# A change to a kernel

A Trainium2 kernel in Tile. Each change is traced through the code before it is run; then its result is given, and at the end why.

## The inputs

From the reference program:

~~~python
kernel_name = 'mk_gps_d2_gnn_r16_a85ec9'
~~~

The reference program's inputs, by name, type and shape:

~~~text
x: float32 [3125, 256]
src: int32 [100000]
dst: int32 [100000]
L0_gnn_W: float32 [256, 256]
L0_gnn_b: float32 [256]
L0_gnn_bn_w: float32 [256]
L0_gnn_bn_b: float32 [256]
L0_mix_Wq: float32 [4, 256, 256]
L0_mix_Wk: float32 [4, 256, 256]
L0_mix_Wv: float32 [4, 256, 256]
L0_mix_Wo: float32 [4, 256, 256]
L0_mix_bo: float32 [4, 256]
L0_mix_ln1_g: float32 [4, 256]
L0_mix_ln1_b: float32 [4, 256]
L0_mix_W1: float32 [4, 256, 1024]
L0_mix_b1: float32 [4, 1024]
L0_mix_W2: float32 [4, 1024, 256]
L0_mix_b2: float32 [4, 256]
L0_mix_ln2_g: float32 [4, 256]
L0_mix_ln2_b: float32 [4, 256]
L0_ffn_W_gat: float32 [256, 16]
L0_ffn_att_src: float32 [4, 4]
L0_ffn_att_dst: float32 [4, 4]
L0_ffn_b_gat: float32 [16]
L0_ffn_ln_gamma: float32 [16]
L0_ffn_ln_beta: float32 [16]
L0_ffn_W1: float32 [4, 256, 512]
L0_ffn_b1: float32 [4, 512]
L0_ffn_W2: float32 [4, 512, 256]
L0_ffn_b2: float32 [4, 256]
L0_ffn_edge_index: int32 [2, 65536]
L1_gnn_W1a: float32 [256, 512]
L1_gnn_b1a: float32 [512]
L1_gnn_W1b: float32 [512, 512]
L1_gnn_b1b: float32 [512]
L1_gnn_W2a: float32 [512, 512]
L1_gnn_b2a: float32 [512]
L1_gnn_W2b: float32 [512, 256]
L1_gnn_b2b: float32 [256]
L1_gnn_eps1: float32 []
L1_gnn_eps2: float32 []
L1_mix_Wqkv: float32 [1536, 256]
L1_mix_Wout: float32 [256, 512]
L1_mix_bout: float32 [256]
L1_ffn_gamma: float32 [256]
L1_ffn_beta: float32 [256]
L1_ffn_Wr: float32 [256, 8]
L1_ffn_br: float32 [8]
L1_ffn_W1: float32 [8, 256, 512]
L1_ffn_b1: float32 [8, 512]
L1_ffn_W2: float32 [8, 512, 256]
L1_ffn_b2: float32 [8, 256]
~~~

## The kernel

This version passes the check below. Parts that the changes do not touch are left out, as marked.

~~~python
from contextlib import ExitStack
import concourse.bass as bass
import concourse.tile as tile
from concourse import mybir
from concourse.masks import make_identity
from concourse._compat import with_exitstack
F32 = mybir.dt.float32
BF16 = mybir.dt.bfloat16
I32 = mybir.dt.int32
AF = mybir.ActivationFunctionType
OP = mybir.AluOpType
AX = mybir.AxisListType
PSUM = bass.MemoryType.PSUM
DRAM = bass.MemoryType.DRAM
P = 128
N = 3125
D = 256
NT = 25
# ... lines 19 to 24 stand in the diff
EPS = 1e-5
WIN = 4
CHUNK = 8
CLR = 3052
BEFORE = 1024.0
BAD = 16777216.0
MASKED = -1.0e30
def rows_of(t):
    return P if t < NT - 1 else LAST
def tiles_of(g):
    return list(range(4 * g, min(4 * g + 4, NT)))
def cols_of(g):
    return min(512, N - 512 * g)
_FM = [("gnn_b", 2), ("bn_w", 2), ("bn_b", 2), ("ln1_g", 8), ("ln1_b", 8), ("ln2_g", 8), ("ln2_b", 8),
       ("mix_b1", 32), ("f0_b1", 16), ("b1a", 4), ("b2a", 4), ("gamma", 2), ("beta", 2), ("f1_b1", 32)]
_BC = [("att_src", 16), ("att_dst", 16), ("b_gat", 16), ("ln_gamma", 16), ("ln_beta", 16), ("eps1", 1), ("eps2", 1)]
def _offsets(spec):
    at, out = 0, {}
    for name, n in spec:
        out[name] = (at, n)
        at += n
    return out, at
FM, NFM = _offsets(_FM)
BC, NBC = _offsets(_BC)
@with_exitstack
def tile_gps(ctx: ExitStack, tc: tile.TileContext, a, out):
    nc = tc.nc
    V, S, G, T = nc.vector, nc.scalar, nc.gpsimd, nc.tensor
    const = ctx.enter_context(tc.tile_pool(name="const", bufs=1))
    small = ctx.enter_context(tc.tile_pool(name="small", bufs=2))
    work = ctx.enter_context(tc.tile_pool(name="work", bufs=2))
    dram = ctx.enter_context(tc.tile_pool(name="dram", bufs=1, space=DRAM))
    def ctile(shape, name, dt=F32):
        return const.tile(shape, dt, name=name, tag=name)
    ident = ctile([P, P], "ident")
# ... lines 60 to 64 left out
    fm = ctile([P, NFM], "fm")
    nc.sync.dma_start(fm, a["fm"])
    bc = ctile([P, NBC], "bc")
    nc.sync.dma_start(bc, a["bc"])
    def fcol(name, i):
        at = FM[name][0] + i
        return fm[:, at:at + 1]
    def bcast(name):
        at, n = BC[name]
        return bc[:, at:at + n]
    masks = {}
    for w in (32, 64):
        m = ctile([P, P], f"mask{w}")
        V.memset(m, 0.0)
        for i in range(P // w):
            V.memset(m[i * w:(i + 1) * w, i * w:(i + 1) * w], 1.0)
        masks[w] = m
    xs = ctile([P, NT, D], "xs")
    xn_d = dram.tile([N, D], F32, name="xn_d")
    xf_d = dram.tile([P, 2, N], F32, name="xf_d")
    AT = dram.tile([P * CLR * 25], F32, name="AT")
    C2 = dram.tile([P * CLR * 25], F32, name="C2")
    CT = dram.tile([NT, P, NT, P], F32, name="CT")
# ... lines 88 to 93 stand in the diff
        k = 1
        for s in shape:
            k *= s
        def t_(nm, dt=F32):
            return small.tile([P, k], dt, name=nm, tag=f"{nm}_{k}")
        v, h, y, z = t_("rs_v"), t_("rs_h", I32), t_("rs_y"), t_("rs_z")
        vv = v[:r]
        if len(shape) == 2:
            vv = vv.rearrange("p (a b) -> p a b", a=shape[0])
        V.tensor_scalar(vv, var, EPS, None, op0=OP.add)
        V.tensor_scalar(h[:r], v[:r].bitcast(I32), 1, None, op0=OP.logical_shift_right)
        V.tensor_scalar(y[:r].bitcast(I32), h[:r], -1.0, 1597463007.0, op0=OP.mult, op1=OP.add)
        for _ in range(3):
            V.scalar_tensor_tensor(z[:r], y[:r], -0.5, y[:r], op0=OP.mult, op1=OP.mult)
            V.tensor_tensor(z[:r], z[:r], v[:r], op=OP.mult)
            V.scalar_tensor_tensor(y[:r], z[:r], 1.5, y[:r], op0=OP.add, op1=OP.mult)
        return y
    def ln_stats(xaps, r):
        k = len(xaps)
        mv = small.tile([P, 4, 2], F32, name="ln_mv", tag="ln_mv")
        for j, x in enumerate(xaps):
            st = small.tile([P, 6], F32, name="ln_st", tag="ln_st", bufs=4)
            V.bn_stats(st[:r], x)
            V.bn_aggr(mv[:r, j, :], st[:r])
        rstd = rsqrt(mv[:r, :k, 1], r, [k])
        nmr = small.tile([P, 4], F32, name="ln_nmr", tag="ln_nmr")
        V.scalar_tensor_tensor(nmr[:r, :k], mv[:r, :k, 0], -1.0, rstd[:r, :k], op0=OP.mult, op1=OP.mult)
        return rstd, nmr
    def normed(outs, xaps, r):
        rstd, nmr = ln_stats(xaps, r)
        for j, (o, x) in enumerate(zip(outs, xaps)):
            V.tensor_scalar(o, x, rstd[:r, j:j + 1], nmr[:r, j:j + 1], op0=OP.mult, op1=OP.add)
# ... lines 126 to 135 stand in the diff
                S.activation(outT[:, c, :n], p[:, :n], AF.Identity, scale=g[c], bias=b[c])
            elif c:
                S.activation(outT[:, c, :n], p[:, :n], AF.Copy)
            else:
                V.tensor_copy(outT[:, c, :n], p[:, :n])
    def load_rows(dst, src, g, eng=None):
        eng = eng or nc.sync
        ts = tiles_of(g)
        if len(ts) == 4:
            eng.dma_start(dst, src[512 * g:512 * (g + 1), :].rearrange("(t p) d -> p t d", p=P))
        else:
            eng.dma_start(dst[:LAST, 0, :], src[512 * g:N, :])
    def store_rows(dst, src, g):
        ts = tiles_of(g)
        if len(ts) == 4:
            nc.sync.dma_start(dst[512 * g:512 * (g + 1), :].rearrange("(t p) d -> p t d", p=P), src)
        else:
            nc.sync.dma_start(dst[512 * g:N, :], src[:LAST, 0, :])
    def add_bias(p, r, row):
        T.matmul(p, lhsT=ones_row[0:1, :r], rhs=row, start=False, stop=True)
    def experts_hidden(ps, pool, w1, xT, n, nhb, bias, bufs=10):
        hid = []
        for hb in range(nhb):
            ph = ps.tile([P, 512], F32, name="mm", tag="mm", bufs=2)
            for k in range(2):
                T.matmul(ph[:, :n], lhsT=w1[:, k, hb * P:(hb + 1) * P], rhs=xT[:, k, :n],
                         start=(k == 0), stop=(k == 1))
            h = pool.tile([P, 512], F32, name="hid", tag="hid", bufs=bufs)
            S.activation(h[:, :n], ph[:, :n], AF.Gelu, bias=bias[hb])
            hid.append(h)
        return hid
    def keys(ep, ps, src, dst, n_edges, by_src, tag):
        rows, rest = n_edges // P, n_edges % P
# ... lines 169 to 173 left out
        with tc.tile_pool(name=f"eload{tag}", bufs=1) as lp:
# ... lines 175 to 187 left out
            sf = lp.tile([P, nb, P], F32, name=f"sf{tag}", tag=f"sf{tag}")
# ... lines 189 to 204 left out
    def split_rows(r):
        return [(0, r)] if r % 16 == 0 else [(0, r - r % 16), (r - r % 16, r)]
    class Edges:
        after = mybir.DependencyInfo(mybir.DependencyClass.Sync, mybir.DependencyReason.DATA)
# ... lines 209 to 217 left out
        def prepare(self, wins):
# ... lines 219 to 225 left out
            for i, wi in enumerate(wins):
                if i % 2 == 0:
                    n = min(2, len(wins) - i) * WIN * P
                    at = wi * WIN * P
# ... lines 230 to 242 left out
            dump = self.dump
            sel = small.tile([P, CHUNK * WIN], F32, name="e_sel", tag="e_sel")
# ... lines 245 to 251 left out
        def scatter(self, wi, part=None):
# ... lines 253 to 255 left out
            val, idx, at = self.val, self.idx, wi * WIN
            first, last = wi == 0, wi == self.nwin - 1
            for j in range(WIN) if part is None else range(part * WIN // 2, (part + 1) * WIN // 2):
# ... lines 259 to 267 left out
                if not first and not (self.started and last):
                    for o in self.before:
                        tc.add_manual_dep(s.ins, o.ins.name, self.after, reason="the window before")
# ... lines 271 to 285 left out
    ep = edge_stack.enter_context(tc.tile_pool(name="ep", bufs=1))
    with ExitStack() as st:
        with tc.tile_pool(name="ps_keys", bufs=1, space=PSUM) as ps:
            key_a = keys(ep, ps, a["src"], a["dst"], E0, True, "a")
            key_b = keys(ep, ps, a["esrc"], a["edst"], E1, False, "b")
        mp = st.enter_context(tc.tile_pool(name="mix", bufs=1))
        mw = st.enter_context(tc.tile_pool(name="mixw", bufs=1))
        ps = st.enter_context(tc.tile_pool(name="ps_mix", bufs=1, space=PSUM))
        w_before = ep.tile([P, WIN, 512], BF16, name="w_before", tag="w_before")
        V.memset(w_before, 1.0)
        for j in range(WIN):
            G.affine_select(out=w_before[:, j, :], in_=w_before[:, j, :], compare_op=OP.is_ge, fill=BEFORE,
                            base=-j * P, pattern=[[1, 512]], channel_multiplier=-1)
        dump = ep.tile([P, CHUNK, WIN], F32, name="dump", tag="dump")
        G.iota(dump, pattern=[[0, CHUNK], [P, WIN]], base=NN, channel_multiplier=1,
               allow_small_or_imprecise_dtypes=True)
# ... lines 302 to 308 left out
        for g in range(NG):
            ts = tiles_of(g)
            r = rows_of(ts[-1])
            xg = work.tile([P, 4, D], F32, name="xg", tag="rows")
# ... lines 313 to 315 left out
        def layer_weights(l):
# ... lines 317 to 320 left out
            w1 = mw.tile([P, 2, 1024], F32, name="w1", tag="w1")
            nc.sync.dma_start(w1, a["mix_w1"][l])
            w2 = mw.tile([P, 8, D], F32, name="w2", tag="w2")
            nc.sync.dma_start(w2, a["mix_w2"][l])
            rows = mw.tile([1, 2 * D], F32, name="rows", tag="rows")
# ... lines 326 to 339 left out
        for l in range(LAYERS):
            wqkv, wo, w1, w2, rows = weights[l] if l in weights else layer_weights(l)
            kmax = mp.tile([P, D], F32, name="kmax", tag="kmax")
            for g in range(NG):
                ts = tiles_of(g)
                r = rows_of(ts[-1])
                nx = work_rows(len(ts), r)
                normed(nx, [xs[:r, t, :] for t in ts], r)
                hT = work.tile([P, 2, 512], F32, name="hT", tag="hT")
# ... lines 349 to 351 left out
                    pqk = ps.tile([P, 512], F32, name="mm", tag="mm", bufs=2)
# ... lines 353 to 371 left out
            pt = ps.tile([P, 512], F32, name="tr", tag="tr", bufs=2)
# ... lines 373 to 376 left out
            pb = ps.tile([P, 512], F32, name="tr", tag="tr", bufs=2)
# ... lines 378 to 410 left out
            for b in range(2):
                po = ps.tile([P, D], F32, name="o", tag="o", bufs=2)
                T.matmul(po, lhsT=ctxT[:, b, :], rhs=wo[:, b, :], start=True, stop=True)
                V.tensor_scalar(cw[:, b, :], po, ksum[:, b:b + 1], None, op0=OP.mult)
            for g in range(NG):
# ... lines 416 to 420 left out
                for j, t in enumerate(ts):
                    po = ps.tile([P, D], F32, name="o", tag="o", bufs=2)
# ... lines 423 to 427 left out
                nx = work_rows(len(ts), r)
                normed(nx, [xs[:r, t, :] for t in ts], r)
                hT = work.tile([P, 2, 512], F32, name="hT", tag="hT")
                transposed(ps, hT, nx, r, [fcol("ln2_g", 2 * l + c) for c in range(2)],
                           [fcol("ln2_b", 2 * l + c) for c in range(2)])
                hid = experts_hidden(ps, mp, w1, hT, n, 8, [fcol("mix_b1", 8 * l + i) for i in range(8)])
                for j, t in enumerate(ts):
                    po = ps.tile([P, D], F32, name="o", tag="o", bufs=2)
# ... lines 436 to 469 left out
    with ExitStack() as st:
        gp = st.enter_context(tc.tile_pool(name="gnn0", bufs=1))
# ... lines 472 to 479 left out
        with tc.tile_pool(name="ps_g0", bufs=1, space=PSUM) as ps:
# ... lines 481 to 484 left out
                        py = ps.tile([P, 512], F32, name="py", tag="py", bufs=2)
# ... lines 486 to 493 left out
            aggregate(ps, gp, xn, 2, ident, [[0, 1, 2], [3, 4, 5], [6]], done0)
        with tc.tile_pool(name="ps_g0b", bufs=1, space=PSUM) as ps:
            mv = small.tile([P, 2, 2], F32, name="bn_mv", tag="bn_mv")
            for hb in range(2):
                V.bn_aggr(mv[:, hb, :], stats[:, hb].rearrange("p g s -> p (g s)"))
            rstd = rsqrt(mv[:, :, 1], P, [2])
            sc = small.tile([P, 2], F32, name="bn_sc", tag="bn_sc")
            sh = small.tile([P, 2], F32, name="bn_sh", tag="bn_sh")
            wat, bat = FM["bn_w"][0], FM["bn_b"][0]
            V.tensor_tensor(sc, rstd, fm[:, wat:wat + 2], op=OP.mult)
            V.tensor_tensor(sh, mv[:, :, 0], sc, op=OP.mult)
            V.tensor_tensor(sh, fm[:, bat:bat + 2], sh, op=OP.subtract)
            for g in range(NG):
                ts = tiles_of(g)
                r, n = rows_of(ts[-1]), cols_of(g)
                xg = work.tile([P, 4, D], F32, name="xg", tag="rows")
                load_rows(xg, a["x"], g)
                V.tensor_tensor(xs[:r, ts[0]:ts[-1] + 1, :], xs[:r, ts[0]:ts[-1] + 1, :], xg[:r, :len(ts), :],
                                op=OP.add)
                for hb in range(2):
                    y = yT[:, hb, 512 * g:512 * g + n]
                    V.tensor_scalar(y, y, sc[:, hb:hb + 1], sh[:, hb:hb + 1], op0=OP.mult, op1=OP.add)
                for j, t in enumerate(ts):
                    p = ps.tile([P, D], F32, name="trb", tag="trb", bufs=4)
                    for hb in range(2):
                        T.transpose(p[:r, hb * P:(hb + 1) * P], yT[:, hb, t * P:t * P + r], ident)
# ... lines 520 to 562 stand in the diff
        V.memset(agg, 0.0)
        hg = fp.tile([P, NT, 16], F32, name="hg", tag="hg")
        V.memset(hg, 0.0)
        z = fp.tile([P, NT, 4], F32, name="z", tag="z")
        att = {nm: fp.tile([P, NT, 4], F32, name=nm, tag=nm) for nm in ("att_src", "att_dst")}
        as8 = fp.tile([P, NT, 4], F32, name="as8", tag="as8")
        big = fp.tile([P, 1], F32, name="big", tag="big")
        V.memset(big, -MASKED)
        def experts():
            for e in range(4):
                w1 = fp.tile([P, 2, 512], F32, name="f0w1", tag="f0w1", bufs=2)
                nc.sync.dma_start(w1, a["f0_w1"][:, :, 512 * e:512 * (e + 1)])
                w2 = fp.tile([P, 4, D], F32, name="f0w2", tag="f0w2", bufs=2)
                nc.sync.dma_start(w2, a["f0_w2"][:, 4 * e:4 * e + 4, :])
                for g in range(NG):
                    ts = tiles_of(g)
                    r, n = rows_of(ts[-1]), cols_of(g)
                    xg = fp.tile([P, 2, 512], F32, name="xfg", tag="xfg", bufs=2)
                    nc.sync.dma_start(xg[:, :, :n], xf_d[:, :, 512 * g:512 * g + n])
                    hid = experts_hidden(ps, fp, w1, xg, n, 4, [fcol("f0_b1", 4 * e + i) for i in range(4)], bufs=6)
                    yo = fp.tile([P, 4, D], F32, name="yo", tag="yo", bufs=2)
                    for j, t in enumerate(ts):
                        po = ps.tile([P, D], F32, name="o", tag="o", bufs=2)
                        for hb in range(4):
                            T.matmul(po[:r], lhsT=hid[hb][:, j * P:j * P + r], rhs=w2[:, hb, :],
# ... lines 588 to 593 left out
        with ExitStack() as st2:
# ... lines 595 to 599 left out
            for g in range(NG):
                ts = tiles_of(g)
                r = rows_of(ts[-1])
                nx = work_rows(len(ts), r)
                normed(nx, [xs[:r, t, :] for t in ts], r)
                hT = work.tile([P, 2, 512], F32, name="hT", tag="hT")
# ... lines 606 to 613 left out
            for nm in ("att_src", "att_dst"):
                tmp = ap.tile([P, NT, 16], F32, name="atmp", tag="atmp")
                V.tensor_tensor(tmp, hg, bcast(nm)[:, None, :].to_broadcast([P, NT, 16]), op=OP.mult)
                V.tensor_reduce(att[nm].rearrange("p t h -> p (t h)"), tmp.rearrange("p t (h e) -> p (t h) e", e=4),
                                axis=AX.X, op=OP.add)
            for g in range(NG):
                p = ps.tile([P, 512], F32, name="tr", tag="tr", bufs=2)
# ... lines 621 to 631 left out
            for g in range(NG):
                ts = tiles_of(g)
                for t in ts:
                    r = rows_of(t)
                    cnt = ap.tile([P, N], F32, name="cnt", tag="cnt", bufs=2)
# ... lines 637 to 646 left out
                    for k in range(NG):
                        ss = tiles_of(k)
                        q = rows_of(ss[-1])
                        p = ps.tile([P, 512], F32, name="tr", tag="tr", bufs=2)
                        for j, s in enumerate(ss):
                            T.transpose(p[:q, j * P:j * P + r], cnt[:r, s * P:s * P + q], ident[:r, :r])
                        cT = ap.tile([P, 4, P], F32, name="cT", tag="cT", bufs=3)
                        S.activation(cT[:q, :len(ss), :r],
                                     p.rearrange("p (t n) -> p t n", n=P)[:q, :len(ss), :r], AF.Copy)
                        for q0, q1 in split_rows(q):
                            nc.sync.dma_start(CT[t, q0:q1, ss[0]:ss[-1] + 1, :r], cT[q0:q1, :len(ss), :r])
                    if t % 2:
                        next(beside0, None)
                r, n = rows_of(ts[-1]), cols_of(g)
                zg, ad = z[:r, ts[0]:ts[-1] + 1, :], att["att_dst"][:r, ts[0]:ts[-1] + 1, :]
                m = small.tile([P, 4, 4], F32, name="gm", tag="gm")
                pq = small.tile([P, 4, 8], F32, name="pq", tag="pq")
                k = len(ts)
                V.tensor_tensor(zg, zg, ad, op=OP.add)
                V.scalar_tensor_tensor(m[:r, :k], zg, 0.2, zg, op0=OP.mult, op1=OP.max)
                V.tensor_tensor(pq[:r, :k, 0:4], ad, m[:r, :k], op=OP.subtract)
                V.scalar_tensor_tensor(pq[:r, :k, 4:8], ad, 0.2, m[:r, :k], op0=OP.mult, op1=OP.subtract)
                p = ps.tile([P, 512], F32, name="tr", tag="tr", bufs=2)
                for j in range(k):
                    T.transpose(p[:8, j * P:j * P + r], pq[:r, j, :], ident[:r, :r])
                pqT = ap.tile([8, 512], F32, name="pqT", tag="rowsT", bufs=2)
                S.activation(pqT[:, :n], p[:8, :n], AF.Copy)
                nc.sync.dma_start(pq_d[:, 512 * g:512 * g + n], pqT[:, :n])
# ... lines 675 to 680 stand in the diff
                V.tensor_copy(hgp[:, :, h, 5 * h:5 * h + 4], hg[:, :, 4 * h:4 * h + 4])
                V.memset(hgp[:, :, h, 5 * h + 4:5 * h + 5], 1.0)
            for g in range(NG):
                ts = tiles_of(g)
                n, nj, rt = cols_of(g), len(ts), rows_of(ts[-1])
                pq = ap.tile([P, 8, 512], F32, name="pqb", tag="pqb", bufs=2)
                nc.sync.dma_start(pq[:, :, :n], pq_d[:, 512 * g:512 * g + n].rearrange("(o k) n -> o k n", o=1)
                                  .to_broadcast([P, 8, n]))
                pa = ps.tile([P, 512], F32, name="pa", tag="pa", bufs=2)
                for c in range(5):
                    ct = ap.tile([P, 5, 4, P], F32, name="ct", tag="ct", bufs=3)
                    full = 5 if c < 4 else 4
                    for j, t in enumerate(ts):
                        nc.sync.dma_start(ct[:, :full, j, :rt], CT[t, :, 5 * c:5 * c + full, :rt])
                        if c == 4:
                            for q0, q1 in split_rows(LAST):
                                nc.sync.dma_start(ct[q0:q1, 4, j, :rt], CT[t, q0:q1, 24, :rt])
                    for i in range(5):
                        s = 5 * c + i
                        r = rows_of(s)
                        ex = ap.tile([P, 4, 512], F32, name="ex", tag="ex", bufs=3)
                        for h in range(4):
                            V.scalar_tensor_tensor(ex[:r, h, :n], pq[:r, 4 + h, :n], as8[:r, s, h:h + 1],
                                                   pq[:r, h, :n], op0=OP.add, op1=OP.max)
                            S.activation(ex[:r, h, :n], ex[:r, h, :n], AF.Exp, bias=att["att_src"][:r, s, h:h + 1])
# ... lines 706 to 713 left out
                num = ap.tile([20, 512], F32, name="num", tag="num", bufs=2)
                S.activation(num[:, :n], pa[:20, :n], AF.Copy)
                p = ps.tile([P, 512], F32, name="tr", tag="tr", bufs=2)
# ... lines 717 to 720 left out
                V.tensor_scalar(den[:rt, :nj], p5[:, :, :, 4], 1e-16, None, op0=OP.add)
                V.reciprocal(den[:rt, :nj], den[:rt, :nj])
                V.tensor_tensor(agg[:rt, ts[0]:ts[-1] + 1, :].rearrange("p t (h e) -> p t h e", e=4),
                                p5[:, :, :, 0:4], den[:rt, :nj, :, None].to_broadcast([rt, nj, 4, 4]), op=OP.mult)
            for _ in beside0:
                pass
        fp = st.enter_context(tc.tile_pool(name="ffn0b", bufs=1))
        rows = fp.tile([4, D], F32, name="f0rows", tag="f0rows")
        nc.sync.dma_start(rows, a["f0_rows"].rearrange("o (e d) -> (o e) d", d=D))
        def brow(nm):
            return bcast(nm)[:, None, :].to_broadcast([P, NT, 16])
        mean = fp.tile([P, NT], F32, name="g_mean", tag="g_mean")
        var = fp.tile([P, NT], F32, name="g_var", tag="g_var")
        sq = fp.tile([P, NT, 16], F32, name="g_sq", tag="g_sq")
        V.tensor_tensor(agg, agg, brow("b_gat"), op=OP.add)
        V.tensor_reduce(mean, agg, axis=AX.X, op=OP.add)
        V.tensor_scalar(mean, mean, 1.0 / 16, None, op0=OP.mult)
        V.tensor_tensor(agg, agg, mean[:, :, None].to_broadcast([P, NT, 16]), op=OP.subtract)
        V.tensor_tensor(sq, agg, agg, op=OP.mult)
        V.tensor_reduce(var, sq, axis=AX.X, op=OP.add)
        V.tensor_scalar(var, var, 1.0 / 16, None, op0=OP.mult)
        rstd = rsqrt(var, P, [NT])
        V.tensor_tensor(agg, agg, rstd[:, :, None].to_broadcast([P, NT, 16]), op=OP.mult)
        V.tensor_tensor(agg, agg, brow("ln_gamma"), op=OP.mult)
        V.tensor_tensor(agg, agg, brow("ln_beta"), op=OP.add)
# ... lines 746 to 752 stand in the diff
                y = fp.tile([P, 4, D], F32, name="y", tag="y", bufs=6)
                for q0, q1 in split_rows(r):
                    nc.sync.dma_start(y[q0:q1], y_d[t, q0:q1])
                p = ps.tile([P, P], F32, name="gT", tag="gT", bufs=2)
                T.transpose(p[:4, :r], gt[:r, t, :], ident[:r, :r])
                gT = fp.tile([4, P], F32, name="gTs", tag="gTs", bufs=2)
                S.activation(gT[:, :r], p[:4, :r], AF.Copy)
                po = ps.tile([P, D], F32, name="o", tag="o", bufs=3)
                T.matmul(po[:r], lhsT=gT[:, :r], rhs=rows, start=True, stop=True)
                V.tensor_tensor(xs[:r, t, :], xs[:r, t, :], po[:r], op=OP.add)
# ... lines 763 to 768 stand in the diff
        H = gp.tile([P, NT, 512], F32, name="H", tag="H")
        wd = gp.tile([P, 2, D], F32, name="wd", tag="wd")
        ids = {}
        for i in (1, 2):
            at = BC[f"eps{i}"][0]
            one = small.tile([P, 1], F32, name="one_eps", tag="one_eps")
            V.tensor_scalar(one, bc[:, at:at + 1], 1.0, None, op0=OP.add)
            ids[i] = gp.tile([P, P], F32, name=f"id{i}", tag=f"id{i}")
            V.tensor_scalar(ids[i], ident, one, None, op0=OP.mult)
        with ExitStack() as st2:
            xp = st2.enter_context(tc.tile_pool(name="l1x", bufs=1))
            xn = xp.tile([P, NT, D], F32, name="xn1", tag="xn1")
            with ExitStack() as st3:
                qp = st3.enter_context(tc.tile_pool(name="l1m", bufs=1))
                ps = st3.enter_context(tc.tile_pool(name="ps_l1m", bufs=1, space=PSUM))
                wkv = qp.tile([P, 2, 1024], F32, name="wkv", tag="wkv")
                nc.sync.dma_start(wkv, a["l1_wkv"])
                wq = qp.tile([P, 4, D], F32, name="wq", tag="wq")
                nc.sync.dma_start(wq, a["l1_wq"])
                wout = qp.tile([P, 4, D], F32, name="wout", tag="wout")
                nc.sync.dma_start(wout, a["l1_wout"])
                pd = ps.tile([P, 512], F32, name="dots", tag="dots")
                for g in range(NG):
                    ts = tiles_of(g)
                    r = rows_of(ts[-1])
                    nx = [xn[:r, t, :] for t in ts]
# ... lines 795 to 837 left out
            with ExitStack() as st3:
                qp = st3.enter_context(tc.tile_pool(name="l1a", bufs=1))
# ... lines 840 to 847 left out
                def done1(i, g, fb, p, n):
# ... lines 849 to 853 left out
                    S.activation(aT[:, 1, :n], p[:, :n], AF.Copy)
                    hid = qp.tile([P, 4, 512], F32, name="h1", tag="h1", bufs=2)
                    for hb in range(4):
                        ph = ps.tile([P, 512], F32, name="mm", tag="mm", bufs=2)
                        for k in range(2):
                            T.matmul(ph[:, :n], lhsT=w1a[:, k, hb * P:(hb + 1) * P], rhs=aT[:, k, :n],
                                     start=(k == 0), stop=(k == 1))
                        S.activation(hid[:, hb, :n], ph[:, :n], AF.Relu, bias=fcol("b1a", hb))
                    for j, t in enumerate(tiles_of(g)):
                        r = rows_of(t)
                        ph = ps.tile([P, 512], F32, name="mm", tag="mm", bufs=2)
                        for hb in range(4):
                            T.matmul(ph[:r], lhsT=hid[:, hb, j * P:j * P + r], rhs=w1b[:, hb, :],
                                     start=(hb == 0), stop=False)
                        add_bias(ph[:r], r, row)
                        V.tensor_scalar(H[:r, t, :], ph[:r], 0.0, None, op0=OP.max)
                aggregate(ps, qp, xn, 2, ids[1], [[0, 1, 2], [3, 4, 5], [6]], done1)
        with ExitStack() as st3:
            qp = st3.enter_context(tc.tile_pool(name="l1b", bufs=1))
            ps = st3.enter_context(tc.tile_pool(name="ps_l1b", bufs=1, space=PSUM))
            w2a = qp.tile([P, 4, 512], F32, name="w2a", tag="w2a")
            nc.sync.dma_start(w2a, a["w2a"])
            w2b = qp.tile([P, 4, D], F32, name="w2b", tag="w2b")
            nc.sync.dma_start(w2b, a["w2b"])
# ... lines 878 to 883 stand in the diff
                aT = parts2[g]
                if fb % 2:
                    S.activation(aT[:, fb, :n], p[:, :n], AF.Copy)
                else:
                    V.tensor_copy(aT[:, fb, :n], p[:, :n])
                if fb < 3:
                    return
                hid = qp.tile([P, 4, 512], F32, name="h2", tag="h2", bufs=2)
                for hb in range(4):
                    ph = ps.tile([P, 512], F32, name="mm", tag="mm", bufs=2)
                    for k in range(4):
                        T.matmul(ph[:, :n], lhsT=w2a[:, k, hb * P:(hb + 1) * P], rhs=aT[:, k, :n],
                                 start=(k == 0), stop=(k == 3))
                    S.activation(hid[:, hb, :n], ph[:, :n], AF.Relu, bias=fcol("b2a", hb))
                for j, t in enumerate(tiles_of(g)):
                    r = rows_of(t)
                    po = ps.tile([P, D], F32, name="o", tag="o", bufs=2)
                    for k in range(2):
                        T.matmul(po[:r], lhsT=xnT[:, k, t * P:t * P + r], rhs=wd[:, k, :], start=(k == 0), stop=False)
                    for hb in range(4):
                        T.matmul(po[:r], lhsT=hid[:, hb, j * P:j * P + r], rhs=w2b[:, hb, :], start=False, stop=False)
# ... lines 905 to 943 stand in the diff
    k = w.shape[-2] // P
    w = w.reshape(*w.shape[:-2], k, P, w.shape[-1])
    return np.moveaxis(w, -2, -3)
def _side_by_side(w, np):
    b = _blocks(w, np)
    return np.moveaxis(b, 0, 2).reshape(P, b.shape[2], -1)
def _stacked(w, np):
    b = _blocks(w, np)
    return np.moveaxis(b, 0, 1).reshape(P, -1, b.shape[-1])
def _laid_out(i, np):
    def cols(v):
        v = np.asarray(v).reshape(-1, P)
        return v.T
    fm = np.concatenate([cols(i[n]) for n in (
        "L0_gnn_b", "L0_gnn_bn_w", "L0_gnn_bn_b", "L0_mix_ln1_g", "L0_mix_ln1_b", "L0_mix_ln2_g", "L0_mix_ln2_b",
        "L0_mix_b1", "L0_ffn_b1", "L1_gnn_b1a", "L1_gnn_b2a", "L1_ffn_gamma", "L1_ffn_beta", "L1_ffn_b1")], axis=1)
    bc = np.concatenate([np.broadcast_to(np.asarray(i[n]).reshape(1, -1), (P, np.asarray(i[n]).size)) for n in (
        "L0_ffn_att_src", "L0_ffn_att_dst", "L0_ffn_b_gat", "L0_ffn_ln_gamma", "L0_ffn_ln_beta",
        "L1_gnn_eps1", "L1_gnn_eps2")], axis=1)
    wqkv = np.asarray(i["L1_mix_Wqkv"])
    edge = np.asarray(i["L0_ffn_edge_index"])
    return {
        "x": i["x"], "src": i["src"], "dst": i["dst"], "esrc": edge[0], "edst": edge[1], "fm": fm, "bc": bc,
        "mix_wqkv": _blocks(np.concatenate([i["L0_mix_Wq"], i["L0_mix_Wk"], i["L0_mix_Wv"]], axis=-1), np),
# ... lines 968 to 1001 left out
~~~

## The check

Each version is built for the chip and then run in the instruction-level simulator with its race detector on. The run must end, and the outputs must be finite and agree with the reference within bounds. A version can fail by a data race, a semaphore race, a deadlock, NaN or inf, wrong values, a read of memory that it has not written, or a refusal by the build. The simulator fills memory that was never written with NaN and refuses most reads of bytes that still belong to an earlier tile. Tile gives a tile its slot at its first write; tiles of one tag take their slots in the order in which the code first writes them, while other ready work may be reordered; a deadlock over slots is found when the kernel is built.

## Change 1, to the kernel above

~~~diff
--- before.py
+++ after.py
@@ -19,6 +19,12 @@
 NG = 7
 LAST = N - 24 * P
 NN = N * N
+EX = 8
+SLOT = 256
+CAP = 13 * SLOT
+NST = (2 * N + EX * (SLOT - 1)) // SLOT
+XW = D + 4
+HALF = 25 * P
 E0 = 100000
 E1 = 65536
 LAYERS = 4
@@ -88,6 +94,8 @@
     as_d = dram.tile([4, N], F32, name="as_d")
     pq_d = dram.tile([8, N], F32, name="pq_d")
     y_d = dram.tile([NT, P, 4, D], F32, name="y_d")
+    slots = dram.tile([EX * CAP + SLOT, XW], F32, name="slots")
+    y2_d = dram.tile([3 * HALF + NST * SLOT + P, D], F32, name="y2_d")
     AT2 = AT[0:NN].rearrange("(r c) -> r c", c=N)
     C22 = C2[0:NN].rearrange("(r c) -> r c", c=N)
     def rsqrt(var, r, shape):
@@ -126,10 +134,10 @@
     def work_rows(k, r):
         w = work.tile([P, 4, D], F32, name="rows", tag="rows")
         return [w[:r, j, :] for j in range(k)]
-    def transposed(ps, outT, naps, r, g=None, b=None):
+    def transposed(ps, outT, naps, r, g=None, b=None, tag="tr"):
         n = (len(naps) - 1) * P + r
         for c in range(2):
-            p = ps.tile([P, 512], F32, name="tr", tag="tr", bufs=2)
+            p = ps.tile([P, 512], F32, name="tr", tag=tag, bufs=2)
             for j, x in enumerate(naps):
                 T.transpose(p[:, j * P:j * P + r], x[:, c * P:(c + 1) * P], ident[:r, :r])
             if g is not None:
@@ -520,43 +528,27 @@
                     V.tensor_tensor(xs[:r, t, :], xs[:r, t, :], p[:r], op=OP.add)
     edge_stack.close()
     tc.no_sync_barrier()
-    def gates(gp, s, ne, tag):
-        rank = gp.tile([P, NT, ne], F32, name=f"rank{tag}", tag=f"rank{tag}")
-        cmp = gp.tile([P, NT, ne], F32, name=f"cmp{tag}", tag=f"cmp{tag}")
+    def gates(gp, s, ne, tag, nt=NT, r=P, bufs=1):
+        def t_(nm, shape):
+            return gp.tile(shape, F32, name=f"{nm}{tag}", tag=f"{nm}{tag}", bufs=bufs)[:r, :nt]
+        rank, cmp, gt = (t_(nm, [P, s.shape[1], ne]) for nm in ("rank", "cmp", "gt"))
+        top = t_("top", [P, s.shape[1]])
+        s = s[:r, :nt]
         for e in range(ne):
             if e:
-                V.tensor_tensor(cmp[:, :, :e], s[:, :, :e], s[:, :, e:e + 1].to_broadcast([P, NT, e]), op=OP.is_ge)
-            V.tensor_tensor(cmp[:, :, e:], s[:, :, e:], s[:, :, e:e + 1].to_broadcast([P, NT, ne - e]), op=OP.is_gt)
+                V.tensor_tensor(cmp[:, :, :e], s[:, :, :e], s[:, :, e:e + 1].to_broadcast([r, nt, e]), op=OP.is_ge)
+            V.tensor_tensor(cmp[:, :, e:], s[:, :, e:], s[:, :, e:e + 1].to_broadcast([r, nt, ne - e]), op=OP.is_gt)
             V.tensor_reduce(rank[:, :, e], cmp, axis=AX.X, op=OP.add)
-        top = gp.tile([P, NT], F32, name=f"top{tag}", tag=f"top{tag}")
         V.tensor_reduce(top, s, axis=AX.X, op=OP.max)
-        V.tensor_tensor(cmp, s, top[:, :, None].to_broadcast([P, NT, ne]), op=OP.subtract)
+        V.tensor_tensor(cmp, s, top[:, :, None].to_broadcast([r, nt, ne]), op=OP.subtract)
         S.activation(cmp, cmp, AF.Exp)
-        gt = gp.tile([P, NT, ne], F32, name=f"gt{tag}", tag=f"gt{tag}")
         flat = "p t e -> p (t e)"
         V.scalar_tensor_tensor(gt.rearrange(flat), rank.rearrange(flat), 1.5, cmp.rearrange(flat),
                                op0=OP.is_lt, op1=OP.mult)
         V.tensor_reduce(top, gt, axis=AX.X, op=OP.add)
         V.reciprocal(top, top)
-        V.tensor_tensor(gt, gt, top[:, :, None].to_broadcast([P, NT, ne]), op=OP.mult)
-        return gt
-    def mixture(ps, pool, xT, w1, w2, rows, bname, gt, ne, after=None):
-        for g in range(NG):
-            ts = tiles_of(g)
-            r, n = rows_of(ts[-1]), cols_of(g)
-            for e in range(ne):
-                hid = experts_hidden(ps, pool, w1[:, :, 512 * e:512 * (e + 1)], xT[:, :, 512 * g:512 * g + n], n, 4,
-                                     [fcol(bname, 4 * e + i) for i in range(4)])
-                for j, t in enumerate(ts):
-                    po = ps.tile([P, D], F32, name="o", tag="o", bufs=3)
-                    for hb in range(4):
-                        T.matmul(po[:r], lhsT=hid[hb][:, j * P:j * P + r], rhs=w2[:, 4 * e + hb, :],
-                                 start=(hb == 0), stop=False)
-                    add_bias(po[:r], r, rows[0:1, D * e:D * (e + 1)])
-                    V.scalar_tensor_tensor(xs[:r, t, :], po[:r], gt[:r, t, e:e + 1], xs[:r, t, :],
-                                           op0=OP.mult, op1=OP.add)
-            if after is not None:
-                after(g)
+        V.tensor_tensor(gt, gt, top[:, :, None].to_broadcast([r, nt, ne]), op=OP.mult)
+        return gt, rank
     with ExitStack() as st:
         fp = st.enter_context(tc.tile_pool(name="ffn0", bufs=1))
         agg = fp.tile([P, NT, 16], F32, name="agg", tag="agg")
@@ -675,6 +667,13 @@
         with ExitStack() as st2:
             ps = st2.enter_context(tc.tile_pool(name="ps_gat1", bufs=1, space=PSUM))
             ap = st2.enter_context(tc.tile_pool(name="gat1", bufs=1))
+            blank = ap.tile([P, XW], F32, name="blank", tag="blank")
+            V.memset(blank, 0.0)
+            G.iota(blank[:, D:D + 1], pattern=[[0, 1]], base=2 * HALF, channel_multiplier=1,
+                   allow_small_or_imprecise_dtypes=True)
+            sv = slots.rearrange("(a p) d -> p a d", p=P)
+            for q in range(0, sv.shape[1], 14):
+                nc.sync.dma_start(sv[:, q:q + 14, :], blank[:, None, :].to_broadcast([P, 14, XW]))
             hgp = ap.tile([P, NT, 4, 20], F32, name="hgp", tag="hgp")
             V.memset(hgp, 0.0)
             for h in range(4):
@@ -746,7 +745,7 @@
         score = fp.tile([P, NT, 4], F32, name="score", tag="score")
         V.tensor_reduce(score, agg.rearrange("p t (h e) -> p t e h", e=4), axis=AX.X, op=OP.add)
         V.tensor_scalar(score, score, 0.25, None, op0=OP.mult)
-        gt = gates(fp, score, 4, "a")
+        gt, _ = gates(fp, score, 4, "a")
         with tc.tile_pool(name="ps_f0", bufs=1, space=PSUM) as ps:
             for t in range(NT):
                 r = rows_of(t)
@@ -763,6 +762,85 @@
                 for e in range(4):
                     V.scalar_tensor_tensor(xs[:r, t, :], y[:r, e, :], gt[:r, t, e:e + 1], xs[:r, t, :],
                                            op0=OP.mult, op1=OP.add)
+    moe = ctx.enter_context(tc.tile_pool(name="moe", bufs=1))
+    ei = moe.tile([P, EX], F32, name="ei", tag="ei")
+    G.iota(ei, pattern=[[1, EX]], base=0, channel_multiplier=0, allow_small_or_imprecise_dtypes=True)
+    nxt = moe.tile([P, EX], F32, name="nxt", tag="nxt")
+    V.tensor_scalar(nxt, ei, float(CAP), None, op0=OP.mult)
+    def router(ps, moe):
+        def mtile(shape, name, dt=F32):
+            return moe.tile(shape, dt, name=name, tag=name)
+        tri = mtile([P, P], "tri")
+        V.memset(tri, 1.0)
+        G.affine_select(out=tri, in_=tri, compare_op=OP.is_ge, fill=0.0, base=-1, pattern=[[1, P]], channel_multiplier=-1)
+        ones = mtile([P, P], "ones")
+        V.memset(ones, 1.0)
+        wr = mtile([P, 2, EX], "wr")
+        nc.sync.dma_start(wr, a["wr"])
+        br = mtile([1, EX], "br")
+        nc.sync.dma_start(br, a["f1_rows"][0:1, EX * D:EX * D + EX])
+        b2 = mtile([EX, D], "b2")
+        nc.sync.dma_start(b2, a["f1_rows"][0:1, 0:EX * D].rearrange("o (e d) -> (o e) d", d=D))
+        node = mtile([P, NT], "node")
+        G.iota(node, pattern=[[P, NT]], base=0, channel_multiplier=1, allow_small_or_imprecise_dtypes=True)
+        spread = []
+        def route(g):
+            ts = tiles_of(g)
+            r, k = rows_of(ts[-1]), len(ts)
+            rb = moe.tile([P, 4, XW], F32, name="rb", tag="rb", bufs=2)
+            nx = [rb[:r, j, :D] for j in range(k)]
+            normed(nx, [xs[:r, t, :] for t in ts], r)
+            normed(nx, nx, r)
+            hT = work.tile([P, 2, 512], F32, name="hT", tag="hT")
+            transposed(ps, hT, nx, r, [fcol("gamma", c) for c in range(2)], [fcol("beta", c) for c in range(2)], tag="mm")
+            pl = ps.tile([P, 512], F32, name="mm", tag="mm", bufs=2)
+            for j, t in enumerate(ts):
+                for c in range(2):
+                    T.matmul(pl[:r, EX * j:EX * j + EX], lhsT=hT[:, c, j * P:j * P + r], rhs=wr[:, c, :],
+                             start=(c == 0), stop=False)
+                add_bias(pl[:r, EX * j:EX * j + EX], r, br)
+            sc = moe.tile([P, 4, EX], F32, name="r_sc", tag="r_sc", bufs=2)
+            V.tensor_copy(sc[:r, :k, :], pl[:r, :EX * k].rearrange("p (t e) -> p t e", e=EX))
+            gt, rank = gates(moe, sc, EX, "r", nt=k, r=r, bufs=2)
+            sel, pos, oh = (moe.tile([P, 4, EX], F32, name=f"r_{nm}", tag=f"r_{nm}", bufs=2)[:r, :k]
+                            for nm in ("sel", "pos", "oh"))
+            V.tensor_scalar(sel, rank, 1.5, None, op0=OP.is_lt)
+            pp = ps.tile([P, 512], F32, name="mm", tag="mm", bufs=2)
+            sf = sel.rearrange("p t e -> p (t e)")
+            T.matmul(pp[:r, :EX * k], lhsT=tri[:r, :r], rhs=sf, start=True, stop=True)
+            T.matmul(pp[:, 64:64 + EX * k], lhsT=ones[:r, :], rhs=sf, start=True, stop=True)
+            for j in range(k):
+                V.tensor_tensor(pos[:, j, :], pp[:r, EX * j:EX * j + EX], nxt[:r], op=OP.add)
+                V.tensor_tensor(nxt, nxt, pp[:, 64 + EX * j:64 + EX * j + EX], op=OP.add)
+            at = moe.tile([P, 4, 2], F32, name="r_at", tag="r_at", bufs=2)
+            ati = moe.tile([P, 4, 2], I32, name="r_ati", tag="r_ati", bufs=2)
+            V.tensor_copy(rb[:r, :k, D], node[:r, ts[0]:ts[-1] + 1])
+            for i in range(2):
+                V.tensor_scalar(oh, rank, float(i), None, op0=OP.is_equal)
+                V.tensor_tensor(sel, oh, pos, op=OP.mult)
+                V.tensor_reduce(at[:r, :k, i], sel, axis=AX.X, op=OP.add)
+                V.tensor_tensor(sel, oh, gt, op=OP.mult)
+                V.tensor_reduce(rb[:r, :k, D + 2 + i], sel, axis=AX.X, op=OP.add)
+                if i == 0:
+                    V.tensor_tensor(sel, oh, ei[:r, None, :].to_broadcast([r, k, EX]), op=OP.mult)
+                    V.tensor_reduce(rb[:r, :k, D + 1], sel, axis=AX.X, op=OP.add)
+            V.tensor_copy(ati[:r, :k], at[:r, :k])
+            for j in range(k):
+                for i in range(2):
+                    d = G.indirect_dma_start(out=slots, out_offset=bass.IndirectOffsetOnAxis(ap=ati[:r, j, i:i + 1], axis=0),
+                                             in_=rb[:r, j, :], in_offset=None)
+                    for o in spread:
+                        tc.declare_no_dep(d.ins, o.ins, reason="every place is given once")
+                    spread.append(d)
+            for j, t in enumerate(ts):
+                p = ps.tile([P, 512], F32, name="mm", tag="mm", bufs=2)
+                T.transpose(p[:EX, :r], gt[:, j, :], ident[:r, :r])
+                gT = moe.tile([EX, P], F32, name="r_gT", tag="r_gT", bufs=2)
+                S.activation(gT[:, :r], p[:EX, :r], AF.Copy)
+                po = ps.tile([P, D], F32, name="o", tag="o", bufs=2)
+                T.matmul(po[:r], lhsT=gT[:, :r], rhs=b2, start=True, stop=True)
+                V.tensor_tensor(xs[:r, t, :], xs[:r, t, :], po[:r], op=OP.add)
+        return route
     with ExitStack() as st:
         gp = st.enter_context(tc.tile_pool(name="l1", bufs=1))
         xnT = gp.tile([P, 2, N], F32, name="xnT", tag="xnT")
@@ -878,6 +956,7 @@
             rows2 = qp.tile([1, 2 * D], F32, name="rows2", tag="rows2")
             nc.sync.dma_start(rows2, a["l1_rows"])
             parts2 = {}
+            route = router(ps, qp)
             def done2(i, g, fb, p, n):
                 if not fb:
                     parts2[g] = qp.tile([P, 4, 512], F32, name="a2T", tag="a2T", bufs=2)
@@ -905,39 +984,107 @@
                     T.matmul(po[:r], lhsT=ones_row[0:1, :r], rhs=rows2[0:1, D:2 * D], start=False, stop=False)
                     add_bias(po[:r], r, rows2[0:1, 0:D])
                     V.tensor_tensor(xs[:r, t, :], xs[:r, t, :], po[:r], op=OP.add)
+                route(g)
             aggregate(ps, qp, H, 4, ids[2], [[g] for g in range(NG)], done2)
     with ExitStack() as st:
         fp = st.enter_context(tc.tile_pool(name="ffn1", bufs=1))
-        w1 = fp.tile([P, 2, 8 * 512], F32, name="f1w1", tag="f1w1")
-        nc.sync.dma_start(w1, a["f1_w1"])
-        w2 = fp.tile([P, 32, D], F32, name="f1w2", tag="f1w2")
-        nc.sync.dma_start(w2, a["f1_w2"])
-        rows = fp.tile([1, 8 * D + 8], F32, name="f1rows", tag="f1rows")
-        nc.sync.dma_start(rows, a["f1_rows"])
-        wr = fp.tile([P, 2, 8], F32, name="wr", tag="wr")
-        nc.sync.dma_start(wr, a["wr"])
-        xT = fp.tile([P, 2, N], F32, name="xT", tag="xT")
-        logit = fp.tile([P, NT, 8], F32, name="logit", tag="logit")
-        V.memset(logit, 0.0)
-        with tc.tile_pool(name="ps_f1", bufs=1, space=PSUM) as ps:
-            for g in range(NG):
-                ts = tiles_of(g)
-                r = rows_of(ts[-1])
-                nx = work_rows(len(ts), r)
-                normed(nx, [xs[:r, t, :] for t in ts], r)
-                normed(nx, nx, r)
-                transposed(ps, xT[:, :, 512 * g:512 * g + cols_of(g)], nx, r,
-                           [fcol("gamma", c) for c in range(2)], [fcol("beta", c) for c in range(2)])
-                pl = ps.tile([P, 32], F32, name="pl", tag="pl")
-                for j, t in enumerate(ts):
-                    for k in range(2):
-                        T.matmul(pl[:r, 8 * j:8 * j + 8], lhsT=xT[:, k, t * P:t * P + r], rhs=wr[:, k, :],
-                                 start=(k == 0), stop=False)
-                    add_bias(pl[:r, 8 * j:8 * j + 8], r, rows[0:1, 8 * D:8 * D + 8])
-                V.tensor_copy(logit[:r, ts[0]:ts[-1] + 1, :], pl[:r, :8 * len(ts)].rearrange("p (t e) -> p t e", e=8))
-            gt = gates(fp, logit, 8, "b")
-            mixture(ps, fp, xT, w1, w2, rows, "f1_b1", gt, 8,
-                    after=lambda g: store_rows(out, xs[:, 4 * g:4 * g + len(tiles_of(g)), :], g))
+        ps = st.enter_context(tc.tile_pool(name="ps_f1", bufs=1, space=PSUM))
+        def stile(shape, name, dt=F32):
+            return fp.tile(shape, dt, name=name, tag=name)
+        base = stile([P, EX], "t_base")
+        cnt = stile([P, EX], "t_cnt")
+        nti = stile([P, EX], "t_nti", I32)
+        nt = stile([P, EX], "t_nt")
+        cum = stile([P, EX], "t_cum")
+        V.tensor_scalar(base, ei, float(CAP), None, op0=OP.mult)
+        V.tensor_tensor(cnt, nxt, base, op=OP.subtract)
+        V.tensor_scalar(nti, cnt, float(SLOT - 1), None, op0=OP.add)
+        V.tensor_scalar(nti, nti, 8, None, op0=OP.logical_shift_right)
+        V.tensor_copy(nt, nti)
+        V.tensor_copy(cum, nt)
+        for e in range(1, EX):
+            V.tensor_tensor(cum[:, e:e + 1], cum[:, e:e + 1], cum[:, e - 1:e], op=OP.add)
+        num = stile([P, NST], "t_num")
+        G.iota(num, pattern=[[1, NST]], base=0, channel_multiplier=0, allow_small_or_imprecise_dtypes=True)
+        past = stile([P, NST, EX], "t_past")
+        tmp = stile([P, NST, EX], "t_tmp")
+        te, first, off = (stile([P, NST], f"t_{nm}") for nm in ("e", "first", "off"))
+        V.tensor_tensor(past, num[:, :, None].to_broadcast([P, NST, EX]), cum[:, None, :].to_broadcast([P, NST, EX]),
+                        op=OP.is_ge)
+        V.tensor_reduce(te, past, axis=AX.X, op=OP.add)
+        V.tensor_tensor(tmp, past, nt[:, None, :].to_broadcast([P, NST, EX]), op=OP.mult)
+        V.tensor_reduce(first, tmp, axis=AX.X, op=OP.add)
+        V.tensor_tensor(first, num, first, op=OP.subtract)
+        V.tensor_scalar(off, te, float(CAP // SLOT), None, op0=OP.mult)
+        V.tensor_tensor(off, off, first, op=OP.add)
+        V.tensor_scalar(off, off, float(EX * CAP // SLOT), float(SLOT), op0=OP.min, op1=OP.mult)
+        V.tensor_scalar(te, te, float(EX - 1), None, op0=OP.min)
+        table = stile([P, NST, 2], "table", I32)
+        V.tensor_copy(table[:, :, 0], off)
+        V.tensor_copy(table[:, :, 1], te)
+        b1 = stile([P, NST, 4], "t_b1")
+        V.tensor_tensor(tmp, te[:, :, None].to_broadcast([P, NST, EX]), ei[:, None, :].to_broadcast([P, NST, EX]),
+                        op=OP.is_equal)
+        fb = FM["f1_b1"][0]
+        bb = fm[:, fb:fb + 4 * EX].rearrange("p (e h) -> p h e", h=4)
+        for h in range(4):
+            V.tensor_tensor(past, tmp, bb[:, h, :][:, None, :].to_broadcast([P, NST, EX]), op=OP.mult)
+            V.tensor_reduce(b1[:, :, h], past, axis=AX.X, op=OP.add)
+        lost = stile([P, NST, 2], "t_lost")
+        G.iota(lost, pattern=[[SLOT, NST], [P, 2]], base=0, channel_multiplier=0, allow_small_or_imprecise_dtypes=True)
+        done = []
+        why = "computed from counts, clamped above"
+        for i in range(NST):
+            ro = nc.values_load(table[0:1, i, 0:1], engines=[mybir.EngineType.SP], min_val=0, max_val=EX * CAP,
+                                skip_runtime_bounds_check_because=why)
+            re = nc.values_load(table[0:1, i, 1:2], engines=[mybir.EngineType.SP], min_val=0, max_val=EX - 1,
+                                skip_runtime_bounds_check_because=why)
+            w1 = fp.tile([P, 2, 512], F32, name="f1w1", tag="f1w1", bufs=3)
+            nc.sync.dma_start(w1, a["f1_w1"][:, :, bass.ds(re * 512, 512)])
+            w2 = fp.tile([P, 4, D], F32, name="f1w2", tag="f1w2", bufs=3)
+            nc.sync.dma_start(w2, a["f1_w2"][:, bass.ds(re * 4, 4), :])
+            xr = fp.tile([P, 2, XW], F32, name="xr", tag="xr", bufs=3)
+            nc.sync.dma_start(xr, slots[bass.ds(ro, SLOT), :].rearrange("(c p) d -> p c d", p=P))
+            second = fp.tile([P, 2], F32, name="second", tag="second", bufs=3)
+            gate = fp.tile([P, 2], F32, name="gate", tag="gate", bufs=3)
+            dest = fp.tile([P, 2], I32, name="dest", tag="dest", bufs=3)
+            V.tensor_scalar(second, xr[:, :, D + 1], te[:, i:i + 1], None, op0=OP.not_equal)
+            unused = fp.tile([P, 2], F32, name="unused", tag="unused", bufs=3)
+            V.scalar_tensor_tensor(unused, xr[:, :, D], float(2 * HALF), lost[:, i, :], op0=OP.is_ge, op1=OP.mult)
+            V.tensor_tensor(unused, unused, xr[:, :, D], op=OP.add)
+            V.scalar_tensor_tensor(dest, second, float(HALF), unused, op0=OP.mult, op1=OP.add)
+            V.tensor_tensor(gate, xr[:, :, D + 3], xr[:, :, D + 2], op=OP.subtract)
+            V.tensor_tensor(gate, gate, second, op=OP.mult)
+            V.tensor_tensor(gate, gate, xr[:, :, D + 2], op=OP.add)
+            xT = fp.tile([P, 2, SLOT], F32, name="xT", tag="xT", bufs=2)
+            transposed(ps, xT, [xr[:, c, :D] for c in range(2)], P, [fcol("gamma", c) for c in range(2)],
+                       [fcol("beta", c) for c in range(2)])
+            hid = experts_hidden(ps, fp, w1, xT, SLOT, 4, [b1[:, i, h:h + 1] for h in range(4)], bufs=8)
+            yo = fp.tile([P, 2, D], F32, name="yo", tag="yo", bufs=3)
+            for c in range(2):
+                po = ps.tile([P, D], F32, name="o", tag="o", bufs=3)
+                for h in range(4):
+                    T.matmul(po, lhsT=hid[h][:, c * P:(c + 1) * P], rhs=w2[:, h, :], start=(h == 0), stop=(h == 3))
+                V.tensor_scalar(yo[:, c, :], po, gate[:, c:c + 1], None, op0=OP.mult)
+                d = G.indirect_dma_start(out=y2_d, out_offset=bass.IndirectOffsetOnAxis(ap=dest[:, c:c + 1], axis=0),
+                                         in_=yo[:, c, :], in_offset=None)
+                for o in done:
+                    tc.declare_no_dep(d.ins, o.ins, reason="every result has a place; the dump is not read")
+                done.append(d)
+        for g in range(NG):
+            ts = tiles_of(g)
+            r = rows_of(ts[-1])
+            for i in range(2):
+                y = fp.tile([P, 4, D], F32, name="y2", tag="y2", bufs=4)
+                at = HALF * i + 512 * g
+                if len(ts) == 4:
+                    nc.sync.dma_start(y, y2_d[at:at + 512, :].rearrange("(t p) d -> p t d", p=P))
+                else:
+                    for q0, q1 in split_rows(r):
+                        nc.sync.dma_start(y[q0:q1, 0, :], y2_d[at + q0:at + q1, :])
+                xg = xs[:r, ts[0]:ts[-1] + 1, :]
+                V.tensor_tensor(xg, xg, y[:r, :len(ts), :], op=OP.add)
+            store_rows(out, xs[:, ts[0]:ts[-1] + 1, :], g)
 _OUT = ((N, D), "float32")
 def _blocks(w, np):
     w = np.asarray(w)
~~~

### Trace

1. The hunks in order.
- Constants: `EX = 8`, `SLOT = 256`, `CAP = 3328`, `NST = (6250 + 2040) // 256 = 32`, `XW = 260`, `HALF = 3200`.
- DRAM tiles `slots` [26880, 260] and `y2_d` [17920, 256].
- `transposed` takes a PSUM tag.
- `gates` takes `nt`, `r`, `bufs` and also returns `rank`; `mixture` is removed.
- In pool `gat1`: tile `blank`, and DMAs that fill `slots` through the view `sv`.
- `gt, _ = gates(fp, score, 4, "a")`.
- Pool `moe` with `ei`, `nxt`; `router`/`route` use PSUM tags `mm`, `o` and scatter `rb` into `slots`.
- `route = router(ps, qp)` and `route(g)` inside `done2`.
- The last stage: tables, 32 trips with register-addressed loads, scatters into `y2_d`, a final sum.

2. Does the fill of `slots` tile evenly? `sv.shape[1]` is 26880 / 128 = 210 = 15 × 14. The trips are q = 0, 14, …, 196, and the last covers 196:210. The source `blank[:, None, :].to_broadcast([P, 14, XW])` repeats only on the read side. Every row gets zeros, with column 256 holding 6400 + p, where p is the row modulo 128. All of `slots` is written before any read.

3. Does `gates` still serve call "a"? With `nt = 25`, `r = 128`, the slices are whole tiles and the code equals the old one. For call "r", g < 6 has r = 128, k = 4, and g = 6 has r = 53 (3125 − 3072), k = 1. The merge `"p t e -> p (t e)"` on `[:53, :1]` is contiguous. `rank[:, :, e]` counts earlier entries with `is_ge` and later ones with `is_gt`, so ranks are a permutation and exactly two entries fall below 1.5.

4. PSUM space in `ps_l1b`. `route` uses only `mm` (2 banks) and `o` (2 banks), tags that `done2` already has, which is the purpose of `tag="mm"`. No bank is added. In `ps_f1`: `tr` 2, `mm` 2, `o` 3, a total of 7 of 8 banks.

5. Can `mm` deadlock with two slots? The order of writes is p(c=0), p(c=1), `pl`, `pp`, then one `p` per j. Each is read by instructions that depend only on earlier tiles: `pl` is released by the copy into `sc`, `pp` by the adds into `pos` and `nxt`. At most two are needed at once.

6. Written-bits in `pl` and `pp`. The Trainium skill, "PSUM — Partial Sum Buffer", states that a first matmul clears the bits of the whole bank but not the data. In `pl` each group j runs start, accumulate, `add_bias` before group j+1 starts, and matmuls complete in program order, so no open group loses its bits. In `pp` both matmuls have `start=True, stop=True`, on columns 0:32 and 64:96. The second writes all 128 partitions through `ones[:r, :]`, so `pp[:, 64 + EX * j:…]` is written wherever `nxt` reads it.

7. Are places unique? `tri` keeps 1 where −1 + f − p ≥ 0, that is p < f, so the first matmul gives the count of earlier rows in the tile that chose the expert. `pos` adds `nxt`, which starts at e × 3328 and grows by each tile's totals after the read. A node chooses an expert at most once, so a count is at most 3125 < 3328. The `declare_no_dep` among the `spread` scatters therefore covers disjoint rows. `sel` is reused only after the matmuls read it, an ordinary tracked dependency.

8. Is all of `rb[:r, j, :]` written before the scatter? Columns 0:256 come from `normed`, 256 from `node`, 257 in the `i == 0` branch, 258 and 259 from `D + 2 + i`. All 260 are covered for rows below r. `ati[:r, :k]` holds both i. `gamma` and `beta` are applied in `transposed` both in the router and in the last stage, since `rb` carries the rows before that affine step.

9. The second bias. `xs += gT.T @ b2` adds the gated sum of the biases once, after `normed` has read `xs`. The expert matmuls have no `add_bias` and end at `stop=(h == 3)`, so it is not counted twice.

10. The tables. `cnt + 255` is an integer, so the write to I32 `nti` is exact, and the shift by 8 gives ceil(cnt/256). The tile total is at most (6250 + 8 × 255) // 256 = 32 = `NST`. Example with counts near 781: nt = 4 each, cum = 4, 8, …, 32. Trip 0 gives te = 0, off = 0. Trip 5 gives te = 1, first = 1, off = 14 × 256 = 3584 = 3328 + 256. Trip 31 gives te = 7, first = 3, off = 94 × 256. For a trip past the total, te = 8, off is clamped to 104 × 256 = 26624, and rows 26624:26880 are the spare blank block, inside the tile. `bb` is indexed 4e + h, as the removed `fcol(bname, 4 * e + i)` was.

11. Destinations in `y2_d`. A real row has id < 3125, so `unused` = id and `dest` = id + 3200 × `second`, where `second` is 1 when the first choice differs from `te`. Each node gets row id once and row 3200 + id once. `gate` picks column 258 or 259 to match.

12. Can unused rows collide or run out of bounds? They carry 6400 + p, and `lost` adds 256 i + 128 c. Column 257 is 0, so `second` is 1 whenever te ≠ 0, adding 3200. The highest row is 6527 + 7936 + 128 + 3200 = 17791 < 17920. Rows with te = 0 are 6400 + 256 i + 128 c + p with i ≤ 12, at most 9727. Rows with te ≠ 0 start at 9600 + 256 i. An overlap needs a te = 0 trip at i = 12 together with a te ≠ 0 trip at i = 0, and `te` does not decrease with i, so both cannot occur. The repeated spare block gets a fresh `lost` on each trip. All destinations are distinct, and zero rows give finite values with gate 0.

13. The final reads. They cover rows 512 g to 512 g + 512 for g < 6, then 3072:3125 through `split_rows(53)` = (0, 48), (48, 53), and the same plus 3200. All lie among the rows written in step 11; rows 3125:3200 are never read. The removed edges join scatters to scatters only.

14. Operands and space. GpSimd touches only SBUF and DRAM; each vector instruction has at most one PSUM input. In `l1b`, `H` 50 KiB, `xnT` 24.4 KiB and `xs` 25 KiB stand beside about 46 KiB of printed `qp` tiles, and the router adds about 13 KiB; the tiles of `aggregate` are in lines left out, so the total cannot be formed. `ffn1` shrinks. The loop makes 64 `values_load` calls on SP; the Trainium skill does not say how many registers are available, and each value is used only in its own trip.

15. Weighing. No printed line yields a fault. The riskiest new access is the pair of scatter streams with declared independence. It is closed by `nxt` growing after each `pos` for `slots`, and by the `lost` offset for `y2_d`. What remains open is register pressure, SBUF room in `l1b` and the builder's treatment of the dynamic DMAs, all of which would show as a refusal. The forecast is a pass.

Verdict before the run: it passes the check (chance of passing: 70 in 100).

### Result

The version passed the check. It also gave the right result on a Trainium2 chip.

## Why change 1 passed

A near version failed with a data race:

~~~text
RaceCondition: Single-core race (core 0)
WRITE(y2_d_99) without proper synchronization with prior op WRITE(y2_d_99) that updates DMASW2_49 to 2720, but this WRITE only waited on DMASW2_49 >= 2704. Both are SDMA packets (numbered per (queue, engine) ring, over the whole run, in the order their producers registered them): prior is packet #1354 on SWDGE queue 0 (qPoolDynamic) engine 7; current is packet #1355 on SWDGE queue 0 (qPoolDynamic) engine 7: same ring (engine 7), but no packet from #1354 up to (not including) #1355 carries DMB or WB, and a bit on the later packet itself orders nothing before it. Remedy: DMB or WB on the earlier [cut]
[cut]
~~~

From that version to this one:

~~~diff
--- before.py
+++ after.py
@@ -96,5 +96,5 @@
     y_d = dram.tile([NT, P, 4, D], F32, name="y_d")
     slots = dram.tile([EX * CAP + SLOT, XW], F32, name="slots")
-    y2_d = dram.tile([3 * HALF + P, D], F32, name="y2_d")
+    y2_d = dram.tile([3 * HALF + NST * SLOT + P, D], F32, name="y2_d")
     AT2 = AT[0:NN].rearrange("(r c) -> r c", c=N)
     C22 = C2[0:NN].rearrange("(r c) -> r c", c=N)
@@ -1031,4 +1031,6 @@
             V.tensor_tensor(past, tmp, bb[:, h, :][:, None, :].to_broadcast([P, NST, EX]), op=OP.mult)
             V.tensor_reduce(b1[:, :, h], past, axis=AX.X, op=OP.add)
+        lost = stile([P, NST, 2], "t_lost")
+        G.iota(lost, pattern=[[SLOT, NST], [P, 2]], base=0, channel_multiplier=0, allow_small_or_imprecise_dtypes=True)
         done = []
         why = "computed from counts, clamped above"
@@ -1048,5 +1050,8 @@
             dest = fp.tile([P, 2], I32, name="dest", tag="dest", bufs=3)
             V.tensor_scalar(second, xr[:, :, D + 1], te[:, i:i + 1], None, op0=OP.not_equal)
-            V.scalar_tensor_tensor(dest, second, float(HALF), xr[:, :, D], op0=OP.mult, op1=OP.add)
+            unused = fp.tile([P, 2], F32, name="unused", tag="unused", bufs=3)
+            V.scalar_tensor_tensor(unused, xr[:, :, D], float(2 * HALF), lost[:, i, :], op0=OP.is_ge, op1=OP.mult)
+            V.tensor_tensor(unused, unused, xr[:, :, D], op=OP.add)
+            V.scalar_tensor_tensor(dest, second, float(HALF), unused, op0=OP.mult, op1=OP.add)
             V.tensor_tensor(gate, xr[:, :, D + 3], xr[:, :, D + 2], op=OP.subtract)
             V.tensor_tensor(gate, gate, second, op=OP.mult)
~~~

The weakest place is the scatter into `y2_d`. `tc.declare_no_dep(d.ins, o.ins, ...)` removes the direct edges among the scatters in `done`, so two of them that nothing else orders must not name the same row. Real rows go to id or id + 3200, each once. Unused slot rows carry the `blank` value 6400 + p.

In the near version `dest` was `second * HALF + xr[:, :, D]`. An unused row on partition p went to 6400 + p or 9600 + p on every trip and for both c, and `y2_d` had `3 * HALF + P` = 9728 rows. Several unordered scatters therefore wrote the same dump row. The message names two writes to `y2_d_99`, packets #1354 and #1355 on engine 7; since real rows are distinct and the repair moves only the dump rows, these are two such scatters meeting on a dump row.

The rule is in the message: the same ring does not order two writes unless the earlier packet, or one between them, carries DMB or WB. The Trainium skill, "DMA: Bandwidth & Descriptors", agrees that a later descriptor's completion does not guarantee an earlier write.

This version adds `lost[:, i, :]` = 256 i + 128 c where `xr[:, :, D]` is at least 6400, so each dump row is distinct. The highest is 6527 + 7936 + 128 + 3200 = 17791, inside the 17920 rows. The dump rows are never read, so harm on a chip from the near version is unlikely (not run).

The trace in hindsight. Step 12 decided it: it found the distinct dump rows from `lost`, the bound 17791 < 17920, and excluded the overlap at 9600 to 9727 because `te` does not decrease with i. Step 7 closed the same risk for `slots`. Step 4 formed no bank total for `ps_l1b`, whose `aggregate` lines are left out, and argued only that no bank is added; step 14 could not form the SBUF total of `l1b` and left the 64 `values_load` calls open. The build and the run settle these, and step 15's doubt about the dynamic DMAs: space and registers sufficed and the dynamic DMAs were accepted.

To carry over. When a change removes the edges among indirect scatters with `declare_no_dep`, compute the destination row of every source row, padding and discarded rows included, and check that no two scatters share one. A row that is never read still counts as a write race in the simulator.
